# A change to a kernel

A Trainium2 kernel in raw Bass. Each change is traced through the code before it is run; then its result is given, and at the end why.

## The inputs

From the reference program:

~~~python
kernel_name = 'mk_perceiver_d2_seqx_r4_5978d6'
~~~

The reference program's inputs, by name, type and shape:

~~~text
x: float32 [2, 256, 256]
ctx_1024: float32 [2, 4096, 256]
fside_1x1xSxS2_0: float32 [1, 1, 256, 4096]
L0_xattn_Wq: float32 [256, 512]
L0_xattn_Wk: float32 [256, 512]
L0_xattn_Wv: float32 [256, 512]
L0_xattn_Wo: float32 [512, 256]
L0_xattn_bo: float32 [256]
L0_attn_Wq: float32 [256, 256]
L0_attn_Wk: float32 [256, 256]
L0_attn_Wv: float32 [256, 256]
L0_attn_Wb: float32 [256, 4]
L0_attn_Wgamma: float32 [256, 4]
L0_attn_rot_logit: float32 [4]
L0_attn_conv_q: float32 [256, 4]
L0_attn_conv_k: float32 [256, 4]
L0_attn_conv_v: float32 [256, 4]
L0_attn_o_norm_w: float32 [64]
L0_attn_Wo: float32 [256, 256]
L0_attn_frac_conv_w: float32 [4, 256, 2]
L0_attn_frac_gate_w: float32 [256, 1]
L0_attn_frac_gate_b: float32 [1]
L0_attn_mixer_norm_w: float32 [256]
L0_ffn_router_W: float32 [256, 15]
L0_ffn_router_b: float32 [15]
L0_ffn_sW1: float32 [256, 256]
L0_ffn_sb1: float32 [256]
L0_ffn_sW2: float32 [256, 256]
L0_ffn_sb2: float32 [256]
L0_ffn_eW1: float32 [15, 256, 256]
L0_ffn_eb1: float32 [15, 256]
L0_ffn_eW2: float32 [15, 256, 256]
L0_ffn_eb2: float32 [15, 256]
L1_xattn_Wq: float32 [1024, 256]
L1_xattn_Wk: float32 [1024, 256]
L1_xattn_Wv: float32 [1024, 256]
L1_xattn_Wp: float32 [256, 1024]
L1_attn_wq: float32 [256, 256]
L1_attn_bq: float32 [256]
L1_attn_wk: float32 [256, 256]
L1_attn_bk: float32 [256]
L1_attn_wv: float32 [256, 256]
L1_attn_bv: float32 [256]
L1_attn_wo: float32 [256, 256]
L1_attn_bo: float32 [256]
L1_ffn_wf: float32 [256, 256]
L1_ffn_uf: float32 [256, 256]
L1_ffn_bf: float32 [256]
L1_ffn_wi: float32 [256, 256]
L1_ffn_ui: float32 [256, 256]
L1_ffn_bi: float32 [256]
L1_ffn_wc: float32 [256, 256]
L1_ffn_uc: float32 [256, 256]
L1_ffn_bc: float32 [256]
L1_ffn_wo: float32 [256, 256]
L1_ffn_uo: float32 [256, 256]
L1_ffn_bo: float32 [256]
L1_ffn_in_c: float32 [256]
~~~

## The kernel

This version passes the check below. Parts that the changes do not touch are left out, as marked.

~~~python
from contextlib import ExitStack
import numpy as np
import concourse.bass as bass
from concourse import mybir
F32 = mybir.dt.float32
F32R = mybir.dt.float32r
I32 = mybir.dt.int32
ALU = mybir.AluOpType
ACT = mybir.ActivationFunctionType
AX = mybir.AxisListType
P = 128
FREE = 1
B, S, D, S2 = 2, 256, 256, 4096
T = B * S // P
DC = D // P
LN_EPS = 1e-5
class Core:
    def __init__(self, nc, stack):
        self.nc, self.stack = nc, stack
        self.ps = stack.enter_context(nc.psum_tensor("ps", [P, 8, 512], F32))
        self.X = self.sb("X", [P, T, D])
        self.XN = self.sb("XN", [P, T, D])
        self.XNT = self.sb("XNT", [P, DC, T * P])
        self.ident = self.sb("ident", [P, P])
        self.ones = self.sb("ones", [P, P])
# ... lines 26 to 41 left out
        self.ln_turned, self.ln_ready = self.sem("ln_turned"), self.sem("ln_ready")
# ... lines 43 to 46 left out
def start(nc, c, a):
    cleared = c.sem("ident_cleared")
    with nc.Block() as block:
        @block.sync
        def _(sync):
            load_weights(c, sync, a["wqkv0"], 0)
            load_context(c, sync, a["ctx_t"], 0, range(1))
            sync.dma_start(c.X[:, :, :], a["x"].rearrange("b (u p) d -> p (b u) d", p=P)).then_inc(c.x_in, 16)
# ... lines 55 to 59 left out
        def _(dve):
# ... lines 61 to 63 left out
        def _(pool):
            pool.memset(c.ident[:, :], 0.0).then_inc(cleared, 1)
# ... lines 66 to 83 left out
def norm_vector_moments(c, dve, k):
    if k == 0:
        dve.wait_ge(c.x_in, 16)
    for t in range(T):
        dve.bn_stats(c.stats[:, t, :], c.X[:, t, :]).then_inc(c.ln_part, 1)
# ... lines 89 to 91 left out
def norm_scalar(c, act, k):
    act.wait_ge(c.ln_var, T * (k + 1))
    act.activation(c.deviation[:, :], c.moments[:, :, 1], ACT.Sqrt, bias=c.eps[:, 0:1]).then_inc(c.ln_std, 1)
def norm_vector_rows(c, dve, k):
# ... lines 96 to 98 left out
    for t in range(T):
        dve.tensor_scalar(c.XN[:, t, :], c.X[:, t, :], c.moments[:, t, 0:1], c.inverse[:, t:t + 1],
                          ALU.subtract, ALU.mult).then_inc(c.ln_rows, 1)
def norm_vector_turned(c, dve, k, bank=0):
    dve.wait_ge(c.ln_turned, k + 1)
    dve.tensor_copy(c.XNT[:, :, :], c.ps[:, bank:bank + DC, :]).then_inc(c.ln_ready, 1)
# ... lines 105 to 110 left out
def keep_streaming(c, pe, n, bank=7):
    for _ in range(n):
        pe.matmul(c.ps[:, bank, :], c.WI[:, 0, 0, 0:P], c.WI[:, 0, :, :].rearrange("p j n -> p (j n)"),
                  start=True, stop=True)
# ... lines 115 to 125 left out
def load_bias(c, queue, bias):
    queue.dma_start(c.BIAS[:, :, :], bias.rearrange("(u p) n -> p u n", p=P)).then_inc(c.bias_in, 16)
# ... lines 128 to 131 left out
def cross_attention(nc, c, k, tag, wqkv, w_out, b_out, ctx_t, biased, heads, scale):
    PAIRS, HD = heads // 2, 64
    START = c.iterations
# ... lines 135 to 142 left out
    NP = 2 * NG
    HQ = 4
# ... lines 145 to 147 left out
    with ExitStack() as stack:
# ... lines 149 to 158 left out
        E = sb("scores", [P, NP, HQ, 2, P])
# ... lines 160 to 221 left out
        with nc.Block() as block:
            @block.sync
            def _(sync):
# ... lines 225 to 254 left out
            def _(pool):
                def sums(m, kps=NP):
                    for kp in range(1, kps):
# ... lines 258 to 260 left out
                        pool.tensor_tensor(both(SUM[:, :, :, :]), both((E[:, 0] if kp == 1 else SUM)[:, :, :, :]),
                                           both(E[:, kp, :, :, :]), ALU.add).then_inc(summed, 1)
# ... lines 263 to 274 left out
            def _(pe):
# ... lines 276 to 322 left out
                def scores(p, kp):
                    first = isinstance(p, int) and p == START
# ... lines 325 to 463 left out
                if biased:
# ... lines 465 to 477 left out
                    pe.wait_ge(c.ln_ready, k + 1)
# ... lines 479 to 483 left out
                else:
# ... lines 485 to 488 left out
                    pe.matmul(c.ps[:, 2, 0:D], c.ones[0:1, 0:P], bo[0:1, :], start=True, stop=True).then_inc(b_done, 1)
                    pe.wait_ge(c.ln_ready, k + 1)
# ... lines 491 to 502 left out
            def _(act):
                def keys_out(count, g, bank):
                    act.wait_ge(piece_done, count)
                    act.activation(KT[:, g * KG:(g + 1) * KG], c.ps[:, bank, :], ACT.Copy).then_inc(piece_kept, 1)
                def piece_out(m, which):
# ... lines 508 to 513 left out
                    else:
                        act.wait_ge(piece_done, count)
                        act.activation(VS[:, 4 * g:4 * g + 4, :].rearrange("p a n -> p (a n)"),
                                       c.ps[:, piece_bank(m, which), :], ACT.Copy).then_inc(piece_kept, 1)
                def queries_out(p):
                    act.wait_ge(q_done, p + 1)
                    act.activation(QS[:, :], c.ps[:, QUERIES, 0:S], ACT.Copy, scale=scale).then_inc(q_kept, 1)
                def scores_out(p, kp, attending):
# ... lines 522 to 524 left out
                    act.activation(both(E[:, kp, :, :, :]), scores_bank(kp), ACT.Copy).then_inc(scores_kept, 1)
                def output(m):
                    act.wait_ge(weighed, m + 1)
                    act.activation(OT[:, :], c.ps[:, OUT, :], ACT.Copy).then_inc(o_kept, 1)
                def output_last(m):
                    act.wait_ge(weighed, m + 1)
                    act.wait_ge(projected, 2 * m)
                    for h in range(2):
                        half = slice(h * S, (h + 1) * S)
                        act.activation(OT[:, half], c.ps[:, OUT, half], ACT.Copy).then_inc(
                            o_kept if h else first_kept, 1)
                def exponential(p, kp):
                    act.wait_ge(lowered, NP * p + kp + 1)
                    at = both(E[:, kp, :, :, :])
                    act.activation(at, at, ACT.Exp).then_inc(exp_done, 1)
# ... lines 540 to 568 left out
                def bias_out(kp):
                    act.wait_ge(bias_turned, kp + 1)
                    act.activation(bias_view(kp), turn_view(kp), ACT.Copy).then_inc(bias_kept, 1)
# ... lines 572 to 595 left out
            def _(dve):
# ... lines 597 to 624 left out
                def find_peaks(p):
                    dve.wait_ge(peaks_turned, p + 1)
                    dve.tensor_reduce(c.ps[:, PEAKS, 0:HQ], c.ps[:, TURNED_PEAKS, :].rearrange("p (a j) -> p a j", a=HQ),
                                      AX.X, ALU.max, negate=True).then_inc(peaks_found, 1)
# ... lines 629 to 633 left out
                def sum_late(m):
                    for j in range(2):
                        kp = LATE_SUMS + 2 * j
                        dve.wait_ge(exp_done, NP * m + kp + 2)
                        dve.tensor_tensor(LATE[j].rearrange("p n a j -> p a n j"), E[:, kp, :, :, :],
                                          E[:, kp + 1, :, :, :], ALU.add).then_inc(late_summed, 1)
# ... lines 640 to 687 left out
                if b_out is not None:
                    dve.wait_ge(b_done, 1)
                    for t in range(T):
                        dve.tensor_tensor(c.X[:, t, :], c.X[:, t, :], c.ps[:, 2, 0:D], ALU.add).then_inc(b_added, 1)
# ... lines 692 to 738 left out
def delta_rule(nc, c, k, a):
    H, HD, M = 4, 64, T * 4
    NCH = S // CH
    with ExitStack() as stack:
# ... lines 743 to 749 left out
        CW = sb("conv_w", [P, 3, DC, 4])
# ... lines 751 to 778 left out
        X = sb("inv", [P, M, P])
        XT = sb("inv_t", [P, M, P])
        PR = sb("product", [P, M, P])
# ... lines 782 to 788 left out
        FRS = sb("frac_squares", [P, T, 2])
# ... lines 790 to 846 left out
        with nc.Block() as block:
            @block.sync
            def _(sync):
# ... lines 850 to 864 left out
            def _(pe):
# ... lines 866 to 882 left out
                pe.wait_ge(c.ln_ready, k + 1)
# ... lines 884 to 1006 left out
                def attend(first, b):
                    pe.wait_ge(ut_done, B * (3 + 4 * first - 1) + b + 1)
# ... lines 1009 to 1057 left out
            def _(act):
# ... lines 1059 to 1062 left out
                for s in range(1, 3):
                    act.wait_ge(lin_done, s + 1)
                    for j in range(DC):
                        act.activation(Y[:, s, j, :], c.ps[:, 2 + 2 * s + j, :], ACT.Copy,
                                       scale=CW[:, s, j, 3:4]).then_inc(first_tap, 1)
# ... lines 1068 to 1070 left out
                act.activation(G9[:, :, 8], c.ps[:, 0, 0:T * 16].rearrange("p (t n) -> p t n", n=16)[:, :, 8],
                               ACT.Sigmoid, bias=GB[:, 0:1]).then_inc(gates_done, 1)
# ... lines 1073 to 1077 left out
                for m in range(M):
                    act.activation(U[:, m, :], bank2(6)[:, m * HD:(m + 1) * HD], ACT.Copy,
                                   scale=G9[:, m // H, m % H:m % H + 1]).then_inc(v_ready, 1)
                def next_keys_out(g):
                    act.wait_ge(piece_done, KEYS_BEFORE + g + 1)
                    act.activation(c.KT[:, g * KG:(g + 1) * KG], c.ps[:, key_bank(g), :], ACT.Copy).then_inc(piece_kept, 1)
                for t in range(T):
                    next_keys_out(t)
                    act.wait_ge(norm_sums, 1)
                    for m in range(t * H, (t + 1) * H):
                        act.activation(X[:, m, 0:HD], Q[:, m, :], ACT.Square, accum_out=NQ[:, 0, m:m + 1]).then_inc(act_step, 1)
                for s in range(2):
# ... lines 1090 to 1093 left out
                    act.activation(NS[:, s, :], NQ[:, s, :], ACT.Sqrt, bias=NEPS[:, 0:1]).then_inc(norm_roots, 1)
                for g in range(4, 6):
                    next_keys_out(g)
                for s in range(1, 3):
                    act.wait_ge(turned, s)
                    act.activation(CT[:, s - 1, :, :], c.ps[:, 2 + 2 * s:4 + 2 * s, :], ACT.Copy).then_inc(turned_kept, 1)
                act.wait_ge(turned, 3)
                act.activation(WQ[:, :, :, :, CH:3 * CH].rearrange("p u t x c -> p (u t x) c"),
                               c.ps[:, 0:2, :].rearrange("p a (y c) -> p (a y) c", c=2 * CH),
                               ACT.Copy).then_inc(turned_kept, 1)
# ... lines 1104 to 1106 left out
                for t in range(T):
                    act.activation(FR[:, t, :], bank2(0)[:, t * D:(t + 1) * D], ACT.Square,
                                   accum_out=FRS[:, t, 0:1]).then_inc(act_step, 1)
                act.wait_ge(act_step, M + T)
                act.activation(FRS[:, :, 1], FRS[:, :, 0], ACT.Sqrt, scale=1.0 / D, bias=c.eps[:, 0:1]).then_inc(norm_roots, 1)
                act.wait_ge(uw_done, 1)
                act.activation(U[:, 0:M // B, :].rearrange("p m d -> p (m d)"), c.ps[:, 2, :],
                               ACT.Copy).then_inc(uw_kept, 1)
                act.wait_ge(uw_done, 3)
                for r in range(2):
                    act.activation(w_blocks(0, r), w_rows(0, r), ACT.Copy, scale=-1.0).then_inc(uw_kept, 1)
                def squares(t):
                    for m in range(t * H, (t + 1) * H):
                        act.activation(R[:, m, :], O[:, m, :], ACT.Square, accum_out=NQ[:, 0, m:m + 1]
                                       ).then_inc(act_step, 1)
                for n in range(1, NCH):
                    there = (n % 4 ^ 1) * CH
                    row = slice(n % 4 * CH, n % 4 * CH + CH)
                    for b in range(B):
                        m = (2 * b + n // 4) * H
                        act.wait_ge(ws_done, B * (n - 1) + b + 1)
                        act.activation(by_parity(O[row, m:m + H, :]), step_of(slice(there, there + CH), b),
                                       ACT.Copy).then_inc(o_kept, 1)
                    if n == 5:
                        act.wait_ge(attn_done, B)
                        act.activation(tiles(R2[:, :, :], 0), c.ps[:, 0, :].rearrange("p (b n) -> p b n", b=B),
                                       ACT.Copy).then_inc(attn_kept, 1)
# ... lines 1134 to 1140 left out
                act.activation(early[:, 0, :, :], sums[:, 0, :, :], ACT.Sqrt, scale=1.0 / HD,
                               bias=c.eps[:, 0:1]).then_inc(norm_roots, 1)
# ... lines 1143 to 1146 left out
                act.activation(early[:, 1, :, :], sums[:, 1, :, :], ACT.Sqrt, scale=1.0 / HD,
                               bias=c.eps[:, 0:1]).then_inc(norm_roots, 1)
                for n, t in enumerate((0, 2) + LATE_TILES):
                    act.wait_ge(turned, 3 + n + 1)
                    act.activation(OT[:, :, t * P:(t + 1) * P],
                                   c.ps[:, O_BANKS[t], 0:DC * P].rearrange("p (j n) -> p j n", j=DC),
                                   ACT.Copy).then_inc(turned_kept, 1)
            @block.gpsimd
            def _(pool):
                st = Steps(pool, pool_step)
                pool.wait_ge(loads, 16 * 11)
                pool.wait_ge(c.ln_ready, k + 1)
# ... lines 1159 to 1161 left out
                for j in range(DC):
                    st.add(pool.tensor_scalar(F[:, j, :], c.XNT[:, j, :], FS[:, j:j + 1], None, ALU.mult))
                for i in range(4):
                    d = 2 ** i
                    for j in range(DC):
                        x = c.XNT[:, j, :].rearrange("p (b n) -> p b n", b=B)
# ... lines 1168 to 1183 left out
                eye = c.ident[:, :].unsqueeze(1).to_broadcast([P, H, P])
                for t in range(T - 1):
                    mats = slice(t * H, (t + 1) * H)
                    pool.wait_ge(grams_kept, 3 * t + 2)
                    for inverse in (X, XT):
# ... lines 1189 to 1201 left out
            def _(dve):
# ... lines 1203 to 1215 left out
                for s in range(3):
                    dve.wait_ge(lin_done, s + 1)
                    for i in range(4):
                        for j in range(DC):
                            lin = c.ps[:, 2 + 2 * s + j, :].rearrange("p (b n) -> p b n", b=B)
                            y = Y[:, s, j, :].rearrange("p (b n) -> p b n", b=B)
                            w = CW[:, s, j, 3 - i:4 - i]
# ... lines 1223 to 1241 left out
                for s, out in enumerate([Q, K]):
# ... lines 1243 to 1252 left out
                    st.add(dve.tensor_tensor(R[:, :, 0:32], R[:, :, 0:32], R2[:, :, 0:32], ALU.subtract))
# ... lines 1254 to 1271 left out
                dve.tensor_reduce(NQ[:, 1, :], R2[:, :, :], AX.X, ALU.add).then_inc(norm_sums, 1)
# ... lines 1273 to 1288 left out
                eye = c.ident[:, :].unsqueeze(1).to_broadcast([P, H, P])
                for t in range(T):
# ... lines 1291 to 1296 left out
                    dve.tensor_tensor(by_parity(X[:, mats, :]), src[1], by_parity(mask(2)), ALU.mult).then_inc(grams_kept, 1)
                    if t == T - 1:
                        dve.wait_ge(grams_kept, 3 * t + 2)
                        dve.wait_ge(x_kept, 2 * t)
                        for inverse in (X, XT):
# ... lines 1302 to 1304 left out
                for lev in range(4):
                    def take(t):
                        mats = slice(t * H, (t + 1) * H)
                        dve.wait_ge(x_done, T * lev + t + 1)
                        if lev < 3:
                            dve.tensor_tensor(X[:, mats, :], X[:, mats, :], heads(c.ps[:, 4 + t % 2, :], P),
# ... lines 1311 to 1313 left out
                    for t in range(T):
                        mats = slice(t * H, (t + 1) * H)
                        dve.wait_ge(p_done, T * lev + t + 1)
                        dve.tensor_tensor(PR[:, mats, :], heads(c.ps[:, 2 + t % 2, :], P), mask(4 + lev),
# ... lines 1318 to 1329 left out
                st.alone(dve.tensor_tensor(c.X[:, :, :], c.X[:, :, :], FR[:, :, :], ALU.add))
# ... lines 1331 to 1371 left out
                for n, t in reversed(list(enumerate(LATE_TILES))):
# ... lines 1373 to 1379 left out
                dve.tensor_reduce(NQ[:, 0, t * H:(t + 1) * H], R2[:, t * H:(t + 1) * H, :], AX.X, ALU.add).then_inc(norm_sums, 1)
# ... lines 1381 to 1388 left out
                for n, t in enumerate((0, 2) + LATE_TILES):
                    dve.wait_ge(core_done, n + 1)
                    st.add(dve.tensor_tensor(c.X[:, t, :], c.X[:, t, :], c.ps[:, 2 + t, 0:D], ALU.add))
                st.after()
def before():
    n = 15
    return np.ascontiguousarray(np.broadcast_to(np.tril(np.ones((n, n), np.float32), -1), (P, n, n)))
def experts(nc, c, k, a):
    N, TOP = 15, 3
    E = N + 1
    with ExitStack() as stack:
# ... lines 1400 to 1405 left out
        B1 = sb("b1", [P, E, DC])
        B2 = sb("b2", [E, D])
        RW = sb("router_w", [P, DC, N])
        RB = sb("router_b", [1, N])
        TRI = sb("before", [P, N, N])
        PR = sb("probs", [P, T, N])
        MX = sb("max", [P, T])
        SM = sb("sum", [P, T])
        GT = sb("greater", [P, T, N, N])
        EQ = sb("equal", [P, T, N, N])
        RK = sb("rank", [P, T, N])
        CW = sb("weights", [P, T, E])
        CWT = sb("weights_t", [E, T * P])
        HT = sb("hidden", [P, 2, DC, T * P])
        XS = sb("x_parts", [P, 2, DC, T * P], F32R)
        W1S = sb("w1_parts", [P, 2, 2, DC, D], F32R)
        W2S = sb("w2_parts", [P, 2, 2, DC, D], F32R)
        HS = sb("hidden_parts", [P, 2, 2, DC, T * P], F32R)
        TERMS = ((0, 0), (0, 1), (1, 0))
        x_high, x_low = sem("x_high"), sem("x_low")
        w_high, w_low, h_high, h_low = sem("w_high"), sem("w_low"), sem("h_high"), sem("h_low")
        small_in, weights_in = sem("small_in"), [sem("weights_in_a"), sem("weights_in_b")]
        logits, maxima, exps, step = sem("logits"), sem("maxima"), sem("exps"), sem("step")
        cw_ready, cw_turned, cw_t, b2_done = sem("cw_ready"), sem("cw_turned"), sem("cw_t"), sem("b2_done")
        hidden, relu, relu_dve, added = sem("hidden"), sem("relu"), sem("relu_dve"), sem("added")
        y_done = [sem("y_done_a"), sem("y_done_b")]
        def load_expert(queue, e, s, to, what):
            queue.dma_start(to[:, s, :, :], what[bass.ds(e, 1), :, :, :].rearrange(
                "o p j n -> p (o j) n")).then_inc(weights_in[s], 16)
        def split_hidden(eng, i, s):
            for j in range(DC):
                eng.wait_ge(h_high, 4 * i + 2 * s + j + 1)
                eng.tensor_tensor(HS[:, s, 1, j, :], HT[:, s, j, :], HS[:, s, 0, j, :].bitcast(F32),
                                  ALU.subtract).then_inc(h_low, 1)
        WEIGHTS = [(W1, W1S, a["moe_w1"]), (W2, W2S, a["moe_w2"])]
        with nc.Block() as block:
            @block.sync
            def _(sync):
# ... lines 1444 to 1455 stand in the diff
                                 (TRI[:, :, :], a["moe_before"]), (B1[:, :, :], a["moe_b1"]), (B2[:, :], a["moe_b2"])]:
                    act.dma_start(to, what).then_inc(small_in, 16)
                norm_scalar(c, act, k)
                def split_weights(i, layer, s):
                    raw, parts, _ = WEIGHTS[layer]
                    act.wait_ge(weights_in[s], 32 * i + 32)
# ... lines 1462 to 1479 stand in the diff
                                       bias=B1[:, s, j:j + 1]).then_inc(relu, 1)
# ... lines 1481 to 1486 stand in the diff
                    act.wait_ge(y_done[s], i)
                    act.activation(HT[:, s, 0, :], c.ps[:, 2 * s, :], ACT.Relu,
                                   bias=B1[:, bass.ds(i * 2 + s, 1), 0]).then_inc(relu, 1)
                    act.wait_ge(relu, 2 * DC + 2 * i - 2 + s + 1)
                    act.activation(HS[:, s, 0, 0, :], HT[:, s, 0, :], ACT.Copy).then_inc(h_high, 1)
                    act.wait_ge(relu_dve, 2 * i - 2 + s + 1)
                    act.activation(HS[:, s, 0, 1, :], HT[:, s, 1, :], ACT.Copy).then_inc(h_high, 1)
                def experts_out(i, more):
                    split_weights(i, 1, 0)
                    hidden_out(i, 0)
                    split_weights(i, 1, 1)
                    if more:
                        split_weights(i + 1, 0, 0)
# ... lines 1500 to 1506 stand in the diff
                experts_out(E // 2 - 1, False)
            @block.tensor
# ... lines 1509 to 1527 stand in the diff
                                                 stop=(n == len(TERMS) - 1 and m == DC - 1))
                    last.then_inc(hidden, 1)
                def outputs(i, s):
                    pe.wait_ge(h_low, i * 4 + 2 * s + 2)
                    pe.wait_ge(w_low, 4 * i + 2 + s + 1)
                    for t in range(T):
                        for n, (h, w) in enumerate(TERMS):
                            for m in range(DC):
                                last = pe.matmul(c.ps[:, 4 + 2 * s + t // 2, t % 2 * D:(t % 2 + 1) * D],
# ... lines 1537 to 1565 stand in the diff
                    next_hidden(i, 0)
# ... lines 1567 to 1587 stand in the diff
            def _(dve):
                st = Steps(dve, step)
                norm_vector_moments(c, dve, k)
                norm_vector_rows(c, dve, k)
                norm_vector_turned(c, dve, k)
                dve.wait_ge(x_high, 1)
                dve.tensor_tensor(XS[:, 1, :, :], c.XNT[:, :, :], XS[:, 0, :, :].bitcast(F32),
                                  ALU.subtract).then_inc(x_low, 1)
# ... lines 1596 to 1601 stand in the diff
                                           ALU.mult))
                one = PR[:, :, :].unsqueeze(3).to_broadcast([P, T, N, N])
                other = PR[:, :, :].unsqueeze(2).to_broadcast([P, T, N, N])
                tri = TRI[:, :, :].unsqueeze(1).to_broadcast([P, T, N, N])
                dve.wait_ge(small_in, 16 * 5)
                st.add(dve.tensor_tensor(EQ[:, :, :, :], other, one, ALU.is_equal))
                st.add(dve.tensor_tensor(GT[:, :, :, :], other, one, ALU.is_gt))
                st.after()
                st.alone(dve.tensor_tensor(EQ[:, :, :, :], EQ[:, :, :, :], tri, ALU.mult))
                st.alone(dve.tensor_tensor(GT[:, :, :, :], GT[:, :, :, :], EQ[:, :, :, :], ALU.add))
# ... lines 1612 to 1625 stand in the diff
                                                 scalar=CW[:, t, bass.ds(i * 2 + s, 1)], in1=c.X[:, t, :],
                                                 op0=ALU.mult, op1=ALU.add).then_inc(added, 1)
                def hidden_low(i, s):
                    dve.wait_ge(hidden, i * 2 + s + 1)
# ... lines 1630 to 1638 stand in the diff
                    hidden_low(i, 0)
# ... lines 1640 to 1646 stand in the diff
def head_lanes():
    return np.ascontiguousarray((np.arange(P)[:, None] // 16 == np.arange(8)[None, :]).astype(np.float32))
def quantised_attention(nc, c, k, a):
    HW = 16
    NA = 4 * 2 * HW
    with ExitStack() as stack:
        def sb(name, shape, dt=F32):
            return stack.enter_context(nc.sbuf_tensor(f"quant_{name}", shape, dt))
        def sem(name):
            return c.sem(f"quant_{name}")
        WI, WS = c.WI, c.WS
        BV = sb("b", [P, 4, DC])
        IND = sb("head_lanes", [P, 8])
        IB = sb("ident_bf", [P, P], BF16)
        WIT = sb("w_int_t", [P, 4, DC, D], BF16)
        XI = sb("x_int", [P, DC, T * P], BF16)
        QF = sb("q_float", [P, 3, DC, T * P])
        QI = sb("q_int", [P, 3, DC, T * P], BF16)
        TMP = sb("rounding", [P, DC * T * P])
        BS = sb("b_scale", [P, 4, DC])
        BI = sb("b_int", [P, 4, DC])
        BT = sb("b_tmp", [P, 4, DC])
        COL = sb("max_col", [P, 4])
        MR = sb("max_row", [4, 1])
        DG = sb("max_diag", [4, 4])
        G = c.ps[:, 0, P:P + 12]
        GI = sb("maxima_inverse", [P, 12])
        SC = sb("scalars", [P, 16])
# ... lines 1675 to 1693 left out
        ident_done, products, scores = sem("ident"), sem("products"), sem("scores")
# ... lines 1695 to 1698 left out
        with nc.Block() as block:
            @block.sync
            def _(sync):
# ... lines 1702 to 1707 left out
            def _(pool):
                pool.tensor_copy(IB[:, :], c.ident[:, :]).then_inc(ident_done, 1)
            @block.scalar
            def _(act):
                norm_scalar(c, act, k)
                for n in range(4):
                    act.wait_ge(w_turned, n + 1)
                    act.activation(WIT[:, n, :, :].rearrange("p i n -> p (i n)"), psb[:, (2 + n) * 1024:(2 + n) * 1024 + 512],
                                   ACT.Copy).then_inc(w_kept, 1)
                act.wait_ge(v_turned, 1)
                act.activation(VT[:, :, :].rearrange("p t n -> p (t n)"), psb[:, 2 * 1024:3 * 1024], ACT.Copy).then_inc(v_kept, 1)
                act.wait_ge(a_turned, 1)
                act.activation(AIT[:, :, :].rearrange("p j n -> p (j n)"), psb[:, 4 * 1024:5 * 1024], ACT.Copy).then_inc(a_kept, 1)
            @block.tensor
            def _(pe):
                calls = [0]
                def gather(n, to, streaming):
                    g = calls[0]
                    calls[0] += 1
                    keep_streaming(c, pe, streaming, 1)
                    pe.wait_ge(col, g + 1)
                    pe.transpose(c.ps[0:n, 0, 0:P], COL[:, 0:n], c.ident[:, :]).then_inc(turned, 1)
                    keep_streaming(c, pe, n, 1)
                    pe.wait_ge(diag, g + 1)
                    pe.matmul(G[:, to:to + n], c.ones[0:n, 0:P], DG[0:n, 0:n], start=True, stop=True).then_inc(spread, 1)
# ... lines 1733 to 1738 left out
                keep_streaming(c, pe, 4)
# ... lines 1740 to 1742 left out
                keep_streaming(c, pe, 5)
# ... lines 1744 to 1746 left out
                pe.wait_ge(c.ln_ready, k + 1)
                gather(1, 0, 6)
                keep_streaming(c, pe, 8, 1)
# ... lines 1750 to 1758 left out
                keep_streaming(c, pe, 18, 1)
                for ts in range(4):
                    keep_streaming(c, pe, 1, 1)
# ... lines 1762 to 1786 left out
                keep_streaming(c, pe, 6, 1)
# ... lines 1788 to 1793 left out
                keep_streaming(c, pe, 3, 1)
# ... lines 1795 to 1800 left out
                for j in range(DC):
                    pe.wait_ge(o_float, j + 1)
                    for t in range(T):
                        last = pe.transpose(c.ps[:, 2 + t // 2, t % 2 * D + j * P:t % 2 * D + (j + 1) * P],
                                            OF[:, j, t * P:(t + 1) * P], c.ident[:, :])
# ... lines 1806 to 1808 left out
            def _(dve):
# ... lines 1810 to 1812 left out
                def gather(n, at, beside=None):
# ... lines 1814 to 1816 left out
                    if n == 1:
                        dve.tensor_reduce(DG[0:1, 0:1], c.ps[0:1, 0, 0:P], AX.X, ALU.max).then_inc(diag, 1)
                    else:
                        do(dve.tensor_reduce(MR[0:n, :], c.ps[0:n, 0, 0:P], AX.X, ALU.max))
                        dve.tensor_scalar(DG[0:n, 0:n], c.ident[0:n, 0:n], MR[0:n, 0:1], None,
# ... lines 1822 to 1826 left out
                def column(n, src):
                    return dve.tensor_reduce(COL[:, n:n + 1], src, AX.X, ALU.max, apply_absolute_value=True)
                def quantise(out, src, factor, n, shape):
                    tmp = TMP[:, 0:shape]
                    do(dve.tensor_scalar(tmp, src, factor, ROUND, ALU.mult, ALU.add))
                    return dve.tensor_scalar(out, tmp, ROUND, float(n), ALU.subtract, ALU.min)
                def whole(x, y, r, up=False):
                    do(dve.tensor_scalar(y, x, BIG, None, ALU.min))
                    st.add(dve.tensor_tensor(x, x, y, ALU.subtract))
                    do(dve.tensor_scalar(r, y, BIG, BIG, ALU.add, ALU.subtract))
                    do(dve.tensor_tensor(y, r, y, ALU.is_lt if up else ALU.is_gt))
                    do(dve.tensor_tensor(r, r, y, ALU.add if up else ALU.subtract))
# ... lines 1839 to 1842 left out
                dve.wait_ge(c.ln_ready, k + 1)
                column(0, c.XNT[:, :, :].rearrange("p j n -> p (j n)")).then_inc(col, 1)
# ... lines 1845 to 1847 left out
                quantise(XI[:, :, :].rearrange("p j n -> p (j n)"), c.XNT[:, :, :].rearrange("p j n -> p (j n)"),
                         inv_x, 127, DC * T * P).then_inc(x_int, 1)
                dve.wait_ge(loads, 16 * 2)
                def biases(lo, hi, scale):
# ... lines 1852 to 1855 left out
                    do(dve.tensor_tensor(BT[:, lo:hi, :], BT[:, lo:hi, :], BI[:, lo:hi, :], ALU.subtract))
                    do(dve.tensor_scalar(BI[:, lo:hi, :], BI[:, lo:hi, :], ROUND, ROUND, ALU.add, ALU.subtract))
# ... lines 1858 to 1904 left out
                for s_ in range(2):
                    st.add(dve.tensor_tensor(A[:, s_::2, :], A[:, s_::2, :], RM[:, :, :], ALU.subtract))
# ... lines 1907 to 1912 left out
                do(dve.tensor_scalar(y1, z2, ROUND, ROUND, ALU.add, ALU.subtract))
                do(dve.tensor_tensor(y2, y1, z2, ALU.is_gt))
                do(dve.tensor_tensor(y1, y1, y2, ALU.subtract))
# ... lines 1916 to 1929 left out
                def round_values():
                    st.after()
                    dve.tensor_scalar(QI[:, 2, :, :].rearrange("p j n -> p (j n)"), v_rounding, ROUND, 127.0,
                                      ALU.subtract, ALU.min).then_inc(q_int, 1)
# ... lines 1934 to 1977 left out
                for half in range(2):
                    dve.wait_ge(o_turned, half + 1)
                    tokens = c.X[:, 2 * half:2 * half + 2, :].rearrange("p u n -> p (u n)")
                    st.add(dve.tensor_tensor(tokens, tokens, c.ps[:, 2 + half, :], ALU.add))
                st.after()
def recurrent(nc, c, k, a, out):
    FG, IG, CG, OG = range(4)
    with ExitStack() as stack:
# ... lines 1986 to 1989 left out
        W, U, BV = c.cell_w, c.cell_u, c.cell_b
        BU = sb("first_b", [P, 3, DC])
# ... lines 1992 to 1999 left out
        o_sums, o_out, o_turned, added = sem("o_sums"), sem("o_out"), sem("o_turned"), sem("added")
        def gate_sums(gate, t, j):
            return c.ps[:, 2 + 3 * t + GATES.index(gate), j * S:(j + 1) * S]
        with nc.Block() as block:
            @block.sync
            def _(sync):
                for half in range(2):
                    sync.wait_ge(added, 2 * half + 2)
                    sync.dma_start(out[half, :, :].rearrange("(u p) d -> p u d", p=P),
                                   c.X[:, 2 * half:2 * half + 2, :]).then_inc(stored, 16)
                sync.wait_ge(stored, 16 * 2)
            @block.tensor
            def _(pe):
                pe.wait_ge(loads, 16 * 3)
                keep_streaming(c, pe, 12, 0)
                norm_tensor(c, pe, k, bank=6)
                keep_streaming(c, pe, 5, 0)
                pe.wait_ge(c.ln_ready, k + 1)
# ... lines 2018 to 2054 left out
            def _(act):
# ... lines 2056 to 2058 left out
                for t in range(B):
                    for n, gate in enumerate(GATES):
                        act.wait_ge(sums, 3 * t + n + 1)
                        for j in range(DC):
                            act.activation(F[:, gate, j, :], gate_sums(gate, t, j),
                                           ACT.Tanh if gate == CG else ACT.Sigmoid,
                                           bias=(BV if t else BU)[:, gate, j:j + 1]).then_inc(gates, 1)
                for j in range(DC):
                    act.wait_ge(o_sums, j + 1)
                    act.activation(H[:, j, :], c.ps[:, j, :], ACT.Tanh,
                                   bias=BV[:, OG, j:j + 1]).then_inc(o_out, 1)
            @block.vector
            def _(dve):
# ... lines 2072 to 2092 left out
                for t in range(T):
                    dve.wait_ge(o_turned, t + 1)
                    dve.tensor_tensor(c.X[:, t, :], c.X[:, t, :], c.ps[:, 2 + t, 0:D], ALU.add).then_inc(added, 1)
                dve.wait_ge(added, T)
def build(nc, a, out, stages=range(6)):
    with ExitStack() as stack:
        c = Core(nc, stack)
        first = ExitStack()
# ... lines 2101 to 2122 left out
                c.BIAS = c.sb("bias", [P, 2, S2])
# ... lines 2124 to 2173 left out
~~~

## The check

Each version is built for the chip and then run in the instruction-level simulator with its race detector on. The run must end, and the outputs must be finite and agree with the reference within bounds. A version can fail by a data race, a semaphore race, a deadlock, NaN or inf, wrong values, a read of memory that it has not written, or a refusal by the build. The simulator fills memory that was never written with NaN and refuses most reads of bytes that still belong to an earlier tile.

## Change 1, to the kernel above

~~~diff
--- before.py
+++ after.py
@@ -1444,12 +1444,15 @@
                 for s in range(2):
                     for raw, _, what in WEIGHTS:
                         load_expert(sync, s, s, raw, what)
-                load_bias(c, sync, a["fside"])
-                with sync.Fori(1, E // 2) as i:
+                def load_pair(i):
                     for layer, (raw, _, what) in enumerate(WEIGHTS):
                         for s in range(2):
                             sync.wait_ge(w_low, 4 * i - 4 + 2 * layer + s + 1)
                             load_expert(sync, i * 2 + s, s, raw, what)
+                load_pair(1)
+                load_bias(c, sync, a["fside"])
+                with sync.Fori(2, E // 2) as i:
+                    load_pair(i)
             @block.scalar
             def _(act):
                 for to, what in [(RW[:, :, :], a["moe_router"]), (RB[:, :], a["L0_ffn_router_b"].unsqueeze(0)),
@@ -1462,18 +1465,7 @@
                     if not (isinstance(i, int) and i == 0):
                         act.wait_ge(y_done[s] if layer else hidden, i if layer else 2 * i - 1 + s)
                     act.activation(parts[:, s, 0, :, :], raw[:, s, :, :], ACT.Copy).then_inc(w_high, 1)
-                split_weights(0, 0, 0)
-                split_weights(0, 0, 1)
-                act.wait_ge(c.ln_ready, k + 1)
-                act.activation(XS[:, 0, :, :], c.XNT[:, :, :], ACT.Copy).then_inc(x_high, 1)
-                split_weights(0, 1, 0)
-                split_weights(0, 1, 1)
-                act.wait_ge(maxima, 1)
-                for t in range(T):
-                    act.activation(PR[:, t, :], c.ps[:, 7, t * 16:t * 16 + N], ACT.Exp, bias=MX[:, t:t + 1],
-                                   accum_out=SM[:, t:t + 1]).then_inc(exps, 1)
-                act.wait_ge(small_in, 16 * 5)
-                for s in range(2):
+                def first_hidden(s):
                     act.wait_ge(hidden, s + 1)
                     for j in range(DC):
                         act.activation(HT[:, s, j, :], c.ps[:, 2 * s + j, :], ACT.Relu,
@@ -1481,6 +1473,20 @@
                     for j in range(DC):
                         act.wait_ge(relu, DC * s + j + 1)
                         act.activation(HS[:, s, 0, j, :], HT[:, s, j, :], ACT.Copy).then_inc(h_high, 1)
+                split_weights(0, 0, 0)
+                act.wait_ge(c.ln_ready, k + 1)
+                act.activation(XS[:, 0, :, :], c.XNT[:, :, :], ACT.Copy).then_inc(x_high, 1)
+                split_weights(0, 0, 1)
+                split_weights(0, 1, 0)
+                split_weights(0, 1, 1)
+                act.wait_ge(small_in, 16 * 5)
+                first_hidden(0)
+                act.wait_ge(maxima, 1)
+                for t in range(T):
+                    act.activation(PR[:, t, :], c.ps[:, 7, t * 16:t * 16 + N], ACT.Exp, bias=MX[:, t:t + 1],
+                                   accum_out=SM[:, t:t + 1]).then_inc(exps, 1)
+                split_weights(1, 0, 0)
+                first_hidden(1)
                 def hidden_out(i, s):
                     act.wait_ge(hidden, i * 2 + s + 1)
                     act.wait_ge(h_low, 4 * i - 4 + 2 * s + 2)
@@ -1500,7 +1506,6 @@
                     hidden_out(i, 1)
                     if more:
                         split_weights(i + 1, 0, 1)
-                split_weights(1, 0, 0)
                 split_weights(1, 0, 1)
                 with act.Fori(1, E // 2 - 1) as i:
                     experts_out(i, True)
@@ -1509,19 +1514,22 @@
             def _(pe):
                 keep_streaming(c, pe, 9)
                 norm_tensor(c, pe, k)
-                keep_streaming(c, pe, 5)
-                pe.wait_ge(c.ln_ready, k + 1)
-                pe.wait_ge(small_in, 16 * 5)
-                for t in range(T):
-                    for i in range(DC):
-                        pe.matmul(c.ps[:, 7, t * 16:t * 16 + N], c.XNT[:, i, t * P:(t + 1) * P], RW[:, i, :],
-                                  start=(i == 0), stop=False)
-                    last = pe.matmul(c.ps[:, 7, t * 16:t * 16 + N], c.ones[0:1, 0:P], RB[:, :], start=False, stop=True)
-                last.then_inc(logits, 1)
-                def hidden_sums(i, s):
+                keep_streaming(c, pe, 9)
+                def route():
+                    pe.wait_ge(small_in, 16 * 5)
+                    for t in range(T):
+                        for i in range(DC):
+                            pe.matmul(c.ps[:, 7, t * 16:t * 16 + N], c.XNT[:, i, t * P:(t + 1) * P], RW[:, i, :],
+                                      start=(i == 0), stop=False)
+                        last = pe.matmul(c.ps[:, 7, t * 16:t * 16 + N], c.ones[0:1, 0:P], RB[:, :],
+                                         start=False, stop=True)
+                    last.then_inc(logits, 1)
+                def hidden_sums(i, s, first=False):
                     pe.wait_ge(w_low, 4 * i + s + 1)
                     for j in range(DC):
-                        for n, (w, x) in enumerate(TERMS):
+                        for n, (x, w) in enumerate(TERMS):
+                            if first and n == 2 and j == 0:
+                                pe.wait_ge(x_low, 1)
                             for m in range(DC):
                                 last = pe.matmul(c.ps[:, 2 * s + j, :], W1S[:, s, w, m, j * P:(j + 1) * P],
                                                  XS[:, x, m, :], start=(n == m == 0),
@@ -1537,29 +1545,33 @@
                                                  HS[:, s, h, m, t * P:(t + 1) * P], W2S[:, s, w, m, :],
                                                  start=(n == m == 0), stop=(n == len(TERMS) - 1 and m == DC - 1))
                     last.then_inc(y_done[s], 1)
-                pe.wait_ge(x_low, 1)
-                for s in range(2):
-                    hidden_sums(0, s)
-                outputs(0, 0)
-                pe.wait_ge(exps, T)
-                outputs(0, 1)
-                pe.wait_ge(cw_ready, 2)
-                for t in range(T):
-                    last = pe.transpose(c.ps[0:E, 0, t * P:(t + 1) * P], CW[:, t, :], c.ident[:, :])
-                last.then_inc(cw_turned, 1)
-                pe.wait_ge(cw_t, 1)
-                for t in range(T):
-                    last = pe.matmul(c.ps[:, 2 + t // 2, t % 2 * D:(t % 2 + 1) * D], CWT[:, t * P:(t + 1) * P],
-                                     B2[:, :], start=True, stop=True)
-                last.then_inc(b2_done, 1)
+                def turn_shares():
+                    pe.wait_ge(cw_ready, 2)
+                    pe.wait_ge(h_low, 4 * (E // 2 - 1) + 2)
+                    for t in range(T):
+                        last = pe.transpose(c.ps[0:E, 0, t * P:(t + 1) * P], CW[:, t, :], c.ident[:, :])
+                    last.then_inc(cw_turned, 1)
+                def output_bias():
+                    pe.wait_ge(cw_t, 1)
+                    pe.wait_ge(h_low, 4 * (E // 2 - 1) + 4)
+                    for t in range(T):
+                        last = pe.matmul(c.ps[:, 2 + t // 2, t % 2 * D:(t % 2 + 1) * D], CWT[:, t * P:(t + 1) * P],
+                                         B2[:, :], start=True, stop=True)
+                    last.then_inc(b2_done, 1)
                 def next_hidden(i, s):
                     pe.wait_ge(h_low, 4 * i - 4 + 2 * s + 2)
                     hidden_sums(i, s)
                 def next_outputs(i, s):
-                    pe.wait_ge(added, (i * 2 + s) * T)
+                    pe.wait_ge(added, (i * 2 + s - 1) * T)
                     outputs(i, s)
+                pe.wait_ge(x_high, 1)
+                hidden_sums(0, 0, True)
+                route()
+                hidden_sums(0, 1)
+                outputs(0, 0)
                 next_hidden(1, 0)
-                pe.wait_ge(added, T)
+                pe.wait_ge(exps, T)
+                outputs(0, 1)
                 next_hidden(1, 1)
                 next_outputs(1, 0)
                 with pe.Fori(2, E // 2) as i:
@@ -1567,21 +1579,27 @@
                     next_outputs(i - 1, 1)
                     next_hidden(i, 1)
                     next_outputs(i, 0)
+                turn_shares()
                 next_outputs(E // 2 - 1, 1)
+                output_bias()
             @block.gpsimd
             def _(pool):
                 pool.memset(CW[:, :, N:E], 1.0).then_inc(cw_ready, 1)
+                def split_weight(i, layer, s):
+                    raw, parts, _ = WEIGHTS[layer]
+                    pool.wait_ge(w_high, 4 * i + 2 * layer + s + 1)
+                    pool.tensor_tensor(parts[:, s, 1, :, :], raw[:, s, :, :], parts[:, s, 0, :, :].bitcast(F32),
+                                       ALU.subtract).then_inc(w_low, 1)
                 def split_weights(i, layer):
-                    raw, parts, _ = WEIGHTS[layer]
                     for s in range(2):
-                        pool.wait_ge(w_high, 4 * i + 2 * layer + s + 1)
-                        pool.tensor_tensor(parts[:, s, 1, :, :], raw[:, s, :, :], parts[:, s, 0, :, :].bitcast(F32),
-                                           ALU.subtract).then_inc(w_low, 1)
+                        split_weight(i, layer, s)
                 split_weights(0, 0)
                 split_weights(0, 1)
-                for s in range(2):
-                    split_hidden(pool, 0, s)
-                with pool.Fori(1, E // 2) as i:
+                split_weight(1, 0, 0)
+                split_hidden(pool, 0, 1)
+                split_weight(1, 0, 1)
+                split_weights(1, 1)
+                with pool.Fori(2, E // 2) as i:
                     split_weights(i, 0)
                     split_weights(i, 1)
             @block.vector
@@ -1596,6 +1614,7 @@
                 dve.wait_ge(logits, 1)
                 dve.tensor_reduce(MX[:, :], c.ps[:, 7, 0:T * 16].rearrange("p (t n) -> p t n", n=16)[:, :, 0:N],
                                   AX.X, ALU.max, negate=True).then_inc(maxima, 1)
+                split_hidden(dve, 0, 0)
                 dve.wait_ge(exps, T)
                 st.alone(dve.reciprocal(SM[:, :], SM[:, :]))
                 st.alone(dve.tensor_tensor(PR[:, :, :], PR[:, :, :], SM[:, :].unsqueeze(2).to_broadcast([P, T, N]),
@@ -1612,14 +1631,12 @@
                 st.alone(dve.tensor_reduce(RK[:, :, :], GT[:, :, :, :], AX.X, ALU.add))
                 dve.scalar_tensor_tensor(out=CW[:, :, 0:N], in0=RK[:, :, :], scalar=TOP - 0.5, in1=PR[:, :, :],
                                          op0=ALU.is_lt, op1=ALU.mult).then_inc(cw_ready, 1)
-                dve.wait_ge(cw_turned, 1)
-                dve.tensor_copy(CWT[:, :], c.ps[0:E, 0, :]).then_inc(cw_t, 1)
-                dve.wait_ge(b2_done, 1)
-                for t in range(T):
-                    dve.tensor_tensor(c.X[:, t, :], c.X[:, t, :], c.ps[:, 2 + t // 2, t % 2 * D:(t % 2 + 1) * D], ALU.add).then_inc(added, 1)
                 def add(i, s):
                     dve.wait_ge(y_done[s], i + 1)
-                    dve.wait_ge(added, i * (2 * T) + T + s * T)
+                    if isinstance(i, int) and i == s == 0:
+                        dve.wait_ge(cw_ready, 2)
+                    else:
+                        dve.wait_ge(added, i * (2 * T) + s * T)
                     for t in range(T):
                         dve.scalar_tensor_tensor(out=c.X[:, t, :],
                                                  in0=c.ps[:, 4 + 2 * s + t // 2, t % 2 * D:(t % 2 + 1) * D],
@@ -1630,9 +1647,9 @@
                     dve.tensor_scalar(HT[:, s, 1, :], c.ps[:, 2 * s + 1, :], B1[:, bass.ds(i * 2 + s, 1), 1], 0.0,
                                       ALU.add, ALU.max).then_inc(relu_dve, 1)
                     split_hidden(dve, i, s)
+                hidden_low(1, 0)
                 add(0, 0)
                 add(0, 1)
-                hidden_low(1, 0)
                 hidden_low(1, 1)
                 add(1, 0)
                 with dve.Fori(2, E // 2) as i:
@@ -1640,7 +1657,14 @@
                     add(i - 1, 1)
                     hidden_low(i, 1)
                     add(i, 0)
+                dve.wait_ge(cw_turned, 1)
+                dve.tensor_copy(CWT[:, :], c.ps[0:E, 0, :]).then_inc(cw_t, 1)
                 add(E // 2 - 1, 1)
+                dve.wait_ge(b2_done, 1)
+                dve.wait_ge(added, E * T)
+                for t in range(T):
+                    dve.tensor_tensor(c.X[:, t, :], c.X[:, t, :], c.ps[:, 2 + t // 2, t % 2 * D:(t % 2 + 1) * D],
+                                      ALU.add).then_inc(added, 1)
 BF16 = mybir.dt.bfloat16
 ROUND = 1.5 * 2.0 ** 23
 BIG = 2.0 ** 23
~~~

### Trace

1. The diff in order.
 - Sync: `load_pair(1)` is issued before `load_bias`, and the loop now runs from 2. Touches W1, W2, `weights_in`, `w_low`, BIAS.
 - Scalar: `first_hidden(s)` becomes a function. The order is now split(0,0,0), XS high, the other splits of pair 0, `first_hidden(0)`, the exponentials, split(1,0,0), `first_hidden(1)`, split(1,0,1).
 - Tensor, start: waits `x_high` instead of `x_low` at first. TERMS is read as (x, w), `route()` follows `hidden_sums(0, 0, True)`, and bank 7 streams 9 instead of 5.
 - Tensor, middle: `next_hidden(1, 0)` precedes `outputs(0, 1)`. `turn_shares` (bank 0) and `output_bias` (banks 2, 3) go to the end, and the `added` threshold drops by T.
 - Pool: split(1,0,0), then `split_hidden(pool, 0, 1)`, then split(1,0,1), layer 1, and the loop from 2.
 - Vector: `split_hidden(dve, 0, 0)` after the maxima, `hidden_low(1, 0)` before `add(0, 0)`, bias addition last, and new `added` waits.

2. Loads. Could a pair-1 load overwrite raw weights still being split? `load_pair(1)` waits `w_low` 1, 2, 3, 4 for W1 s0, W1 s1, W2 s0, W2 s1. The pool increments `w_low` in exactly that order, each after reading the raw tile, and `w_high` came before it. For i=2 the waits are 5..8, and for i=7 they are 25..28. Pool order for pair 1 is (0,0), (0,1), (1,0), (1,1), giving 5, 6, 7, 8. Closed by one engine making all increments in matching order.

3. Early split of pair 1. Does split(1,0,0) overwrite W1S slot 0 under the PE? It waits `weights_in[0]` >= 64 and `hidden` >= 1, and `hidden` reaches 1 after the last matmul of `hidden_sums(0,0)`. The low part waits `w_high` >= 5, so it comes later. Split(1,0,1) waits `hidden` >= 2. These hold.

4. First hidden sums. Is XS low read too early? Terms are (x0,w0), (x0,w1), (x1,w0), and only n=2 reads x1. `pe.wait_ge(x_low, 1)` stands before it at j=0, and later j follow in PE order. `x_high` comes from Scalar after `ln_ready`, so XNT is complete and banks 0, 1 have been evacuated before the PE writes them again. `route()` writes bank 7 after `small_in` 80. Nothing open.

5. Circular waits. Scalar: `first_hidden(0)` needs `hidden` 1, whose inputs are `x_high`, `w_low` 1 and `x_low`. `maxima` needs `route()`, which needs only `small_in`. Split(1,0,0) needs loads that wait `w_low` 1 and 3, available from pair 0. Vector's `hidden_low(1,0)` needs `hidden` 3; the PE gets there with `h_low` 2 and `w_low` 5. Its `h_high` 5 comes from Scalar's `hidden_out(1,0)`, which needs `y_done[0]` 1. No cycle appears.

6. `h_low` at the start. Formerly the pool made all four increments of pair 0. Now Vector makes two for (0,0), in `split_hidden(dve, 0, 0)`, after `h_high` 1 and 2. The pool makes two for (0,1), after `h_high` 3 and 4. The PE in `outputs(0, 0)` waits `pe.wait_ge(h_low, i * 4 + 2 * s + 2)`, which is 2. Question: are the pool's increments ordered after Vector's?
 - `h_high` 3 comes from `first_hidden(1)` on Scalar. Scalar's waits before it, after `first_hidden(0)`, are `maxima` 1, `weights_in[0]` 64, `hidden` 1 and 2, and `relu`.
 - `maxima` is incremented by Vector before its split, so it says nothing about the split. `hidden` 2 comes from `hidden_sums(0,1)`, which waits only `w_low` 2 and stands before `outputs(0,0)` on the PE.
 - The pool itself waits `w_high` 5 and `h_high`, neither fed by Vector's subtraction.
 So no edge runs from Vector's `h_low` increments to the pool's. With Vector late, value 2 can be one increment from each engine or both from the pool, and `outputs(0,0)` then reads `HS[:, 0, 1, ...]` unwritten.

7. `h_low` for pair 1. `outputs(0, 1)` waits 4, meaning (0,0) and (0,1). Could Vector's (1,0) increments come before the pool's (0,1)? Formerly the PE passed `outputs(0, 1)` before `next_hidden(1, 0)`, so `h_low` 4 preceded `hidden` 3.
 Now `next_hidden(1, 0)` waits `h_low` 2 and `w_low` 5 only, and `w_low` 5 is incremented before the pool's `split_hidden(pool, 0, 1)`. Vector then waits `hidden` 3 and `h_high` 5. Scalar reaches `h_high` 5 through split(1,0,1), split(1,1,0) and `hidden_out(1,0)`, whose waits are `hidden` 2 and 3, `weights_in` 64, `h_low` 4*1-4+0+2 = 2, `y_done[0]` 1 and `relu` 5. None requires the pool's (0,1) subtraction.
 The W2 s1 load waits `w_low` 4, also earlier. So `h_low` 4 can be two of (0,0) plus two of (1,0): a second unordered pair of incrementers.

8. Does either engine's typical timing close this? Vector usually reaches (0,0) early, since Scalar performs exponentials and a weight split before `first_hidden(1)`. That is duration, not a wait, and engines synchronise only through semaphores, as the Trainium skill's architecture page states. The finding stands.

9. `added` and bank reuse. `next_outputs(1,0)` waits (2+0-1)*4 = 4, so `add(0,0)` has read banks 4, 5. `next_outputs(7,1)` waits 14*4 = 56, so `add(6,1)` is done. `add(1,0)` waits 8, and `add(7,1)` waits 60. The bias waits E*T = 64 and follows sixteen adds of 4. Vector alone increments it. Closed.

10. End of the stage. `turn_shares` waits `h_low` 30, after both bank 0 and bank 1 readers of (7,0). `output_bias` waits 32 and `cw_t`, so banks 2, 3 are free and CWT is written. `cw_ready` has two incrementers, but all its waits are for the full total 2, so no ambiguity arises. B2 and B1 are covered by `small_in` 80. `add(0,0)` waits `cw_ready` 2.

11. Weighing. Operands are legal and counts agree, and no deadlock shows. The missing orders on `h_low` exist on every build, while wrong bytes would need a rare schedule. A detector that works from happens-before meets the semaphore fault first, at `outputs(0, 0)` or `outputs(0, 1)`. An accompanying data race on HS is the alternative label. The forecast is a semaphore race.

Verdict before the run: it fails with a semaphore race (chance of passing: 8 in 100).

### Result

The version failed with a semaphore race.

~~~text
SemaphoreRace: Pool (I-5117) increments semaphore 201:moe_h_low from 2 to 3 and is not ordered after PE (I-4842)'s wait for it >= 2, which can be met by DVE (I-5176) (incremented it to 1), DVE (I-5178) (incremented it to 2) and also by DVE (I-5176) (incremented it to 1) and this update: on hardware the wait may pass after either.
~~~

## Trying a fix

Step 6 found this fault: Pool's update of moe_h_low from 2 to 3 is its first for (0, 1), and PE's wait for 2 is meant for DVE's two for (0, 0). Step 7 names the like gap before DVE's (1, 0), mended too.

~~~diff
--- before.py
+++ after.py
@@ -1597,4 +1597,5 @@
                 split_weights(0, 1)
                 split_weight(1, 0, 0)
+                pool.wait_ge(h_low, 2)
                 split_hidden(pool, 0, 1)
                 split_weight(1, 0, 1)
@@ -1648,4 +1649,5 @@
                                       ALU.add, ALU.max).then_inc(relu_dve, 1)
                     split_hidden(dve, i, s)
+                dve.wait_ge(h_low, 4)
                 hidden_low(1, 0)
                 add(0, 0)
~~~

The waits chain the increments: Vector 1 and 2, Pool 3 and 4, Vector from 5 on, so each uncounted one follows those a wait counted. Neither wait closes a cycle: Vector's first split needs only h_high 2, and Pool's needs w_high 5 and h_high 4, which Scalar gives without a later Vector step. Operands, counts and the other semaphores stay as they were. The remaining risk is a hidden second fault in the reordered banks or in left-out lines. Chance of passing: 87 in 100.

The patched version passed the check.

The run confirms that the two waits together pass the check; the patched version was not run on a chip. The patch cures the fault. The wait for 4 was not tested alone. It adds an order: Vector's `hidden_low(1, 0)` now also waits for Pool's (0, 1). Moving that split to Vector, before `hidden_low(1, 0)`, would be another mend; it was not run. The forecast's "needs only h_high 2" is false: `dve.wait_ge(logits, 1)` stands earlier on Vector. `logits` needs no Pool step behind the new wait for 2, so this closes no cycle.

## Why change 1 failed

For a wait for at least a count, an increment that the wait did not count is safe if it is ordered after the wait, or after the increments that the wait counted. The message shows one ordered after neither.

Before the change Pool made all four increments of pair 0 in order, and PE passed the wait for 4 before `next_hidden(1, 0)`.

A chip could be harmed (not run). With Vector late and Pool's increments filling the count, PE could read `HS[:, 0, 1, ...]` before it is written.

The trace in hindsight. The verdict before the run was right. Step 6 decided it, and the message names the mixed pair that it foresaw. Step 7's second race, on the wait for 4, is not named by the message; the code of the failing version has it, and the patched version closes it with `dve.wait_ge(h_low, 4)`. Step 8's doubt about usual timing is settled: the checker asks for an order, not a likely schedule. Step 5 says that `route()` "needs only `small_in`", but it also stands behind `hidden_sums(0, 0, True)` on PE; this closes no cycle. The recounts agree: `h_low` waits 2, 4, 30 and 32, and `added` waits 4, 56, 60 and 64.

To carry over. When part of a job that counts up one semaphore moves to a second engine, or a consumer's wait moves behind later work, check for each threshold that every increment which the wait does not count is ordered after that wait or after the increments that it counts. The order may run through other semaphores.
